# A change to a kernel

A Trainium2 kernel in Tile for eight cores. Each change is traced through the code before it is run; then its result is given, and at the end why.

## The inputs

From the reference program:

~~~python
kernel_name = 'mk_decoder_preln_d1_seqx_r4_97a3f2'
~~~

The reference program's inputs, by name, type and shape, before any split over the cores:

~~~text
x: bfloat16 [32, 112, 256]
ctx_1024: bfloat16 [32, 375, 256]
L0_attn_wq: bfloat16 [256, 8, 128]
L0_attn_wk: bfloat16 [256, 8, 128]
L0_attn_wv: bfloat16 [256, 8, 128]
L0_attn_wo: bfloat16 [8, 128, 256]
L0_ffn_w1: bfloat16 [1024, 256]
L0_ffn_b1: bfloat16 [1024]
L0_ffn_w2: bfloat16 [256, 1024]
L0_ffn_b2: bfloat16 [256]
~~~

## The kernel

This version passes the check below.

~~~python
import ml_dtypes
import numpy as np
import concourse.bass as bass
from concourse import mybir
BF = mybir.dt.bfloat16
F16 = mybir.dt.float16
F32 = mybir.dt.float32
I32 = mybir.dt.int32
ACT = mybir.ActivationFunctionType
ALU = mybir.AluOpType
AX = mybir.AxisListType
PSUM = bass.MemoryType.PSUM
NB, T, M, H, D, F = 4, 112, 256, 8, 128, 1024
SCHEDULE = (
    "7k 26a 27a 25a 29a 28a 30a 51b 52a 3k 0c 1a 31b 168c 97a 32a 239a 98a 240a 2b 1k 100a 169c 3a 101a 241a 33a "
    "242a 34a 102a 99a 265b 105a 122a 123c 170c 171a 193b 35a 4a 5c 103a 194a 106a 37a 172a 264b 243a 112a 7c 104a "
    "38a 41a 173b 6c 113a 108a 174a 36c 42a 43a 39a 114a 44a 109a 138a 115a 47a 185a 116a 45c 118a 183a 117a 176a "
    "175a 119c 121c 40a 177a 110a 67a 184a 46b 48c 180a 377a 186a 50c 107b 378b 344a 188a 49a 178a 311a 244a 111b "
    "53a 14a 245a 54b 11a 312b 55b 187b 247a 182b 246a 56b 120b 8a 254a 57b 190a 248a 58b 9b 65a 124a 345b 59b 125b "
    "60b 126b 192a 249c 61b 10a 256a 255a 127b 62b 17a 68a 128b 63a 129b 191b 130b 257a 64a 209a 66a 15b 195a 410a "
    "253c 258b 259b 18b 262c 196b 16a 261c 411b 197b 69a 131b 198b 132b 199b 133b 139a 200b 201b 202b 19a 12b 134a "
    "203b 250a 263c 204a 179b 70a 207a 20a 210a 205a 266a 71a 208a 135a 278a 267b 74a 136a 13a 189b 268b 181a 140a "
    "75a 269b 72a 137a 206a 76a 23a 270b 251b 73a 280a 143a 77a 24b 271b 80a 141a 211a 144a 81a 78a 142a 272b 260a "
    "145a 79a 82a 273b 6k 212a 146a 252b 274b 214a 83a 147a 213a 21a 281b 216a 215a 148a 84a 279b 275c 217a 86a 1k "
    "22a 151a 85a 276a 87a 1k 218a 277a 88a 152a 90a 149a 89b 282a 219a 150a 153a 91a 220a 222a 221b 154a 92a 283a "
    "157a 223a 94b 93b 284b 224a 228a 155a 287a 158a 95b 156a 285a 225a 159a 1k 96b 288a 161a 226a 286a 313b 3k "
    "227a 289a 162a 314b 290a 229a 163a 315b 160b 232a 316a 293a 230a 233a 165b 317d 294a 164b 318d 234a 291a 295a "
    "231b 166b 292a 296a 235b 319a 236b 310a 297a 167b 237b 298a 320a 346b 299a 321a 238b 303a 347b 300a 1k 348b "
    "322a 379b 349a 301a 304b 323a 380b 302a 381b 350a 351a 305a 382a 324a 352a 306a 307b 353a 383c 325a 340b 354a "
    "384c 326a 308b 327a 355a 329a 328a 385a 356a 309b 386b 330b 412a 387a 331c 357a 1k 388a 413a 332a 358b 373b "
    "389a 414a 333a 415a 359b 334a 390a 360b 416b 362b 391b 361a 417b 335b 336a 406b 418a 392b 363a 337a 341a 338b "
    "395a 393b 419a 364a 394a 420a 339b 365a 396b 421a 342a 366a 397c 422a 343a 398a 423a 368d 443a 399a 439b 367a "
    "424b 371d 445a 425b 400d 426b 428a 369a 427a 444a 401c 402d 372d 370a 374a 429b 404c 430c 375a 403d 447a 405c "
    "431a 376a 407a 446a 432a 448a 408a 433a 409a 449a 453a 434a 435a 450a 436a 440a 437a 454a 438a 441a 455a 451a "
    "442a 458a 452a 457a 460a 459a 456a 462a 461a "
)
SLOTS = (
    "01023145200341510602112230345364212516405327141123240011401153020403150041012240753641304225524161145206371642"
    "003006215130150213230420131534601103543220163520103424351263150014023514026130511450322412531061303024352"
)
def input_shard_spec():
    every = ("core_a", "core_b", "hbm")
    return {
        "x": (every, None, None),
        "ctx_1024": (every, None, None),
        "L0_ffn_w1": (every, None),
        "L0_ffn_w2": (None, every),
    }
def _pack(parts):
    where, at = {}, 0
    for k, v in parts.items():
        where[k] = (at, v.shape[1])
        at += v.shape[1]
    return np.concatenate(list(parts.values()), axis=1).astype(ml_dtypes.bfloat16), where
def _consts():
    pos = np.arange(T, dtype=np.float64)
    fr = 2500.0 ** (-np.arange(64, dtype=np.float64) / 64)
    rad = (pos[None, :] * fr[:, None]).astype(np.float32)
    cos = np.tile(np.cos(rad), (2, 1))
    sin = np.tile(np.sin(rad), (2, 1))
    i = np.arange(128)
    blk = np.zeros((128, 2), np.float32)
    blk[:64, 0] = 1
    blk[64:, 1] = 1
    tri, put = np.zeros((128, 56), np.float32), np.zeros((128, 2, T), np.float32)
    for r in (0, 64):
        tri[r:r + 56] = np.where(i[None, :56] > i[:56, None], np.float32(-1e30), np.float32(0))
        tri[r + 56] = -1e30
        for k in range(56):
            put[r + k, 0, k] = put[r + k, 1, 56 + k] = 1
        put[r + 56, 1, 0:56] = 1
    first = {"eye": np.eye(128, dtype=np.float32), "blk": blk}
    one = {
        "cos": cos,
        "sin": np.concatenate([sin, -sin], axis=1),
        "tri": tri,
        "put": put.reshape(128, -1),
    }
    bs = np.zeros((128, 4, T), np.float32)
    for c in range(4):
        bs[c, c] = 1
    bs[32] = 1
    two = {"bsel": bs.reshape(128, -1), "ones": np.ones((128, 128), np.float32)}
    return _pack(first), _pack(one), _pack(two)
class Op:
    def __init__(self, engs, fn, r, w, b):
        self.engs, self.fn, self.r, self.w, self.b = engs, fn, list(r), list(w), b
        self.deps, self.users = set(), set()
        self.eng = self.lead = None
class Buf:
    def __init__(self, make, res=None):
        self.make, self.res, self.tile, self.ops, self.held, self.slot = make, res, None, 0, False, 0
    def __call__(self):
        if self.tile is None:
            self.tile = self.make(self.slot) if self.res else self.make()
        return self.tile
class Plan:
    def __init__(self, limits):
        self.ops, self.last_w, self.readers, self.limits, self.at = [], {}, {}, dict(limits), {}
    def ready(self, key, t):
        self.at[key] = t
    def add(self, b, engs, fn, r=(), w=(), lead=None):
        o = Op(engs, fn, r, w, b)
        o.lead = lead
        for k in o.r + o.w:
            if k in self.last_w:
                o.deps.add(self.last_w[k])
        for k in o.w:
            o.deps.update(self.readers.get(k, ()))
        o.deps.discard(o)
        for k in o.r:
            self.readers.setdefault(k, []).append(o)
        for k in o.w:
            self.last_w[k] = o
            self.readers[k] = []
        o.bufs = list(dict.fromkeys(k[0] if isinstance(k, tuple) else k for k in o.r + o.w))
        o.bufs = [k for k in o.bufs if isinstance(k, Buf) and k.res]
        for k in o.bufs:
            k.ops += 1
        for d in o.deps:
            d.users.add(o)
        o.t0 = max([self.at.get(k, 0.0) for k in o.r] + [0.0])
        self.ops.append(o)
        return o
def dve(n, rate=1.0, ptr=0):
    return 65 + n / (0.96 * rate) + 61 * ptr
def act(n, psum=True, ptr=0):
    return (51 if psum else 93) + n / 1.2 + 93 * ptr
def pl2(n):
    return 60 + 1.98 * n
def pl1(n):
    return 1.04 * n
def pe(k, n):
    return k * max(30.0, n * 0.513)
def kernel(tc, ins, outs):
    nc = tc.nc
    out = outs[0]
    (tab0, where0), (tab1, where1), (tab2, where2) = _consts()
    ctab0 = nc.inline_tensor(tab0)
    ctab1 = nc.inline_tensor(tab1)
    ctab2 = nc.inline_tensor(tab2)
    mm = nc.tensor.matmul
    limits = {"p": 7, "eo": 4, "sq": 3, "AB": 8, "QK": 3, "rx": 2, "P": 6, "PT": 4, "OT": 4, "V": 8, "row": 6, "g4": 2,
              "hq": 4}
    with (
        tc.tile_pool(name="cst", bufs=1) as cst,
        tc.tile_pool(name="wk", bufs=1) as wk,
        tc.tile_pool(name="ps", bufs=1, space=PSUM) as ps,
    ):
        plan = Plan(limits)
        add = plan.add
        def const(shape, dt, name):
            return cst.tile(shape, dt, name=name)
        def bank(shape, dt=F32):
            return Buf(lambda i: ps.tile(shape, dt, tag="p%d" % i, name="p"), "p")
        def bank2(shape, dt=F32):
            return Buf(lambda i: ps.tile(shape, dt, tag="pp%d" % i, name="pp"), "pp")
        def buf(tag, shape, dt=BF):
            return Buf(lambda i: wk.tile(shape, dt, tag="%s%d" % (tag, i), name=tag), tag)
        def own(name, shape, dt=F32):
            return Buf(lambda: cst.tile(shape, dt, name=name))
        def copy(e, dst, src):
            {"dve": nc.vector.tensor_copy, "act": nc.scalar.copy, "pool": nc.gpsimd.tensor_copy}[e](dst, src)
        def V(e):
            return nc.vector if e == "dve" else nc.gpsimd
        x = const([T, NB, M], BF, "x")
        nc.sync.dma_start(out=x[:, 0], in_=ins["x"][0])
        ct0, ct1 = const([128, tab0.shape[1]], BF, "ct0"), const([128, tab1.shape[1]], BF, "ct1")
        nc.scalar.dma_start(out=ct0[:], in_=ctab0[:, :])
        raw, wf = {}, const([128, 512], BF, "wf")
        for k in ("wk", "wq", "wv"):
            raw[k] = const([128, 2, H, D], BF, "raw_" + k)
        cx, wo = const([125, NB, 3, M], BF, "cx"), const([128, H, M], BF, "wo")
        raw["b1"], raw["b2"] = const([4, 2, 128], BF, "raw_b1"), const([1, M], BF, "raw_b2")
        ct2 = const([128, tab2.shape[1]], BF, "ct2")
        for k, dst, src in (
            ("wk", raw["wk"][:, :, 0:4], ins["L0_attn_wk"].rearrange("(c p) h d -> p c h d", c=2)[:, :, 0:4]),
            ("x", x[:, 1:NB], ins["x"][1:NB].rearrange("b t m -> t b m")),
            ("wk", raw["wk"][:, :, 4:8], ins["L0_attn_wk"].rearrange("(c p) h d -> p c h d", c=2)[:, :, 4:8]),
            ("t1", ct1[:], ctab1[:, :]),
            ("wq", raw["wq"][:, :, 0:4], ins["L0_attn_wq"].rearrange("(c p) h d -> p c h d", c=2)[:, :, 0:4]),
            ("wq", raw["wq"][:, :, 4:8], ins["L0_attn_wq"].rearrange("(c p) h d -> p c h d", c=2)[:, :, 4:8]),
            ("wf", wf[:, 0:256], ins["L0_ffn_w1"][:, :]),
            ("wf", wf[:, 256:512].rearrange("p (c f) -> p c f", c=2), ins["L0_ffn_w2"].rearrange("(c p) f -> p c f", p=128)),
            ("wv", raw["wv"][:], ins["L0_attn_wv"].rearrange("(c p) h d -> p c h d", c=2)),
            ("t2", ct2[:], ctab2[:, :]),
            ("cx", cx[:], ins["ctx_1024"].rearrange("b (c p) m -> p b c m", p=125)),
            ("wo", wo[:], ins["L0_attn_wo"].rearrange("h d m -> d h m")),
            ("b1", raw["b1"][:], ins["L0_ffn_b1"].rearrange("(g c p) -> c g p", g=2, c=4)),
            ("b2", raw["b2"][:], ins["L0_ffn_b2"].rearrange("(o m) -> o m", o=1)),
        ):
            nc.sync.dma_start(out=dst, in_=src)
        for k, t in (("x0", 2370), ("t0", 2920), ("wk0", 3660), ("x", 4180), ("wk1", 4970), ("t1", 5430), ("wq0", 6230), ("wq1", 7020), ("wf", 7600),
                     ("wv", 9000), ("t2", 9500), ("cx", 11900), ("wo", 13500), ("b1", 13600), ("b2", 13700)):
            plan.ready(k, t)
        wv = raw["wv"][:].rearrange("p c h d -> p c (h d)")
        def C(name, rows=128):
            t, w_ = (ct0, where0) if name in where0 else (ct1, where1) if name in where1 else (ct2, where2)
            a, w = w_[name]
            return t[0:rows, a:a + w]
        eye = C("eye")
        eyeT = eye[0:T, 0:T]
        cosb = C("cos").unsqueeze(1).broadcast_to([128, 8, T])
        sinb = C("sin").rearrange("p (e t) -> p e t", e=2).unsqueeze(1).broadcast_to([128, 4, 2, T])
        tri, put = C("tri").unsqueeze(1).broadcast_to([128, 4, 56]), C("put").rearrange("p (k t) -> p k t", k=2)
        blk, bsel, ones = C("blk"), C("bsel"), C("ones")
        nhalf = const([128, 1], F32, "nhalf")
        nc.vector.memset(nhalf[:], -0.5)
        n128 = const([128, T], BF, "n128")
        nc.vector.memset(n128[:], -128.0)
        zero = const([128, 256], BF, "zero")
        nc.gpsimd.memset(zero[:], 0.0)
        spare = ps.tile([128, 256], F32, tag="spare", name="spare")
        def idle(n):
            for _ in range(n):
                mm(spare[:], zero[:, 0:128], zero[:], start=True, stop=True)
        b1r = const([128, 2, 128], BF, "b1r")
        nc.vector.memset(b1r[:], 0.0)
        nc.vector.memset(b1r[32:33], 128.0)
        perm = {}
        for k in ("wk", "wq"):
            perm[k] = const([128, 2, 2, H, 64], BF, k + "p")
            for u in range(2):
                for e_ in range(2):
                    def f(e, k=k, e_=e_, u=u):
                        copy(e, perm[k][:, :, e_, u * 4:u * 4 + 4], raw[k][:, :, u * 4:u * 4 + 4, e_ * 64:(e_ + 1) * 64])
                    add(0, {"dve": 198, "act": act(512, False), "pool": pl1(512)}, f, [k + str(u)], [(k + "p", u, e_)])
        wmine = const([128, 512], BF, "wmine")
        wall = const([128, 8, 512], BF, "wall")
        def quant(dst, dkey, src, skey, n, shape, back):
            big = False
            a = buf("big", shape) if big else own("qa" + skey, shape, BF)
            f = buf("big", shape, F16) if big else own("qf" + skey, shape, F16)
            add(1, {"dve": dve(n, 4)}, lambda e: nc.vector.tensor_scalar(a()[:], src, -2.0, 127.0 / 64, ALU.max, ALU.min),
                [skey], [a])
            for s, d, dk, v1, v2 in ((a, f, f, 64.0, 1536.0), (f, dst, dkey, -1536.0, back)):
                o0, o1 = (ALU.mult, ALU.add) if d is f else (ALU.add, ALU.mult)
                def g(e, s=s, d=d, v1=v1, v2=v2, o0=o0, o1=o1):
                    V(e).tensor_scalar(d()[:] if isinstance(d, Buf) else d, s()[:], v1, v2, o0, o1)
                add(1, {"dve": dve(n, 4), "pool": 150 + 0.85 * n}, g, [s], [dk])
        wq_ = own("wfq", [128, 512], BF)
        quant(wq_, wq_, wf[:], "wf", 512, [128, 512], 1.0 / 64)
        quant(b1r[0:4], "b1r", raw["b1"][:], "b1", 256, [4, 2, 128], 0.25)
        b2q = own("b2q", [1, M], BF)
        quant(b2q, b2q, raw["b2"][:], "b2", 256, [1, M], 0.25)
        pw = bank([128, 4, 128], BF)
        def f(e):
            for k in range(4):
                nc.tensor.transpose(pw()[:, k, :], wq_()[:, k * 128:(k + 1) * 128], eye)
        add(0, {"pe": pe(4, 128)}, f, [wq_, "t0"], [pw])
        add(0, {"dve": 331, "act": 478}, lambda e: copy(e, wmine[:], pw()[:].rearrange("p k f -> p (k f)")), [pw], ["wmine"])
        net = {}
        def f(e):
            net["w"] = net["cc"].remote_dma_broadcast_einops(wall[:], wmine[:], remote_sem=net["cc"].sems[2 * NB],
                                                             repeat="R p f -> S p R f")
        add(0, {"pool": 60}, f, ["wmine"], ["wsent"])
        add(0, {"net": 2950}, lambda e: net["cc"].wait_inc(net["cc"].sems[2 * NB], net["w"], acquire=[wall[:]]),
            ["wsent"], ["wall"])
        pc, corr = bank([T, M]), own("corr", [T, M])
        def f(e):
            for c in range(8):
                mm(pc()[:], n128[:], wall[:, c, 256:512], start=(c == 0), stop=False)
            mm(pc()[:], ones[0:1, 0:T], b2q()[:], start=False, stop=True)
        add(1, {"pe": pe(9, 256)}, f, ["wall", b2q, "t2"], [pc])
        def f(e):
            if e == "act":
                nc.scalar.activation(corr()[:], pc()[:], ACT.Copy, scale=1.0 / 16)
            else:
                nc.vector.tensor_scalar(corr()[:], pc()[:], 1.0 / 16, None, ALU.mult)
        add(1, {"dve": 331, "act": 264}, f, [pc], [corr])
        pb, b1c = bank([128, 2, 4]), own("b1c", [128, 2, 4])
        def f(e):
            for g_ in range(2):
                mm(pb()[:, g_, :], b1r[:, g_, :], bsel.rearrange("p (c t) -> p c t", c=4)[:, :, 0], start=True, stop=True)
        add(1, {"pe": pe(2, 112)}, f, ["b1r", "t2"], [pb])
        add(1, {"dve": 75, "act": 70}, lambda e: copy(e, b1c()[:], pb()[:]), [pb], [b1c])
        mine = [const([T, M], BF, "mine%d" % b) for b in range(NB)]
        every = {(b, hf): const([(64, 48)[hf], 8, M], BF, "every%d%d" % (b, hf)) for b in range(NB) for hf in range(2)}
        eye16 = const([T, T], F16, "eye16")
        low16, one16 = const([T, 128], F16, "low16"), const([T, 2, T], F16, "one16")
        nc.gpsimd.memset(low16[:], 0.0)
        nc.gpsimd.memset(low16[0:1], -1536.0)
        nc.gpsimd.memset(one16[:], 1.0)
        add(1, {"dve": 95, "pool": 220}, lambda e: V(e).tensor_scalar(eye16[:], eyeT, 16.0, 0.0, ALU.mult, ALU.add), ["t0"], ["eye16"])
        def transposed(b, dst, src):
            p = bank([128, 2, T], BF)
            def f(e):
                for c in range(2):
                    nc.tensor.transpose(p()[:, c, :], src()[:, c * 128:(c + 1) * 128], eyeT)
            add(b, {"pe": pe(2, T)}, f, [src, "t0"], [p])
            add(b, {"dve": 181, "act": 238}, lambda e: copy(e, dst()[:], p()[:]), [p], [dst])
        def stats(b, tag, xin, xkey):
            st, mv, ve = own("st%s%d" % (tag, b), [T, 6]), own("mv%s%d" % (tag, b), [T, 2]), own("ve%s%d" % (tag, b), [T, 1])
            junk = buf("row", [T, M])
            def f(e):
                if e == "act":
                    nc.scalar.activation(junk()[:], xin(), ACT.Copy, accum_out=st()[:, 0:1])
                    nc.scalar.activation(junk()[:], xin(), ACT.Square, accum_out=st()[:, 1:2])
                else:
                    nc.vector.bn_stats(st()[:], xin())
            lead = add(b, {"dve": 335, "dve2": 335, "act": 2 * (act(256, False) + 93)}, f, [xkey], [st, junk])
            def f(e):
                if e != "pool":
                    nc.vector.bn_aggr(mv()[:], st()[:])
                    return
                mean, a = mv()[:, 0:1], st()
                nc.gpsimd.tensor_scalar(mean, a[:, 0:1], 1.0 / M, 0.0, ALU.mult, ALU.add)
                nc.gpsimd.tensor_tensor(a[:, 2:3], mean, a[:, 0:1], ALU.mult)
                nc.gpsimd.tensor_tensor(a[:, 3:4], a[:, 1:2], a[:, 2:3], ALU.subtract)
                nc.gpsimd.tensor_scalar(ve()[:], a[:, 3:4], 1.0 / M, 1e-5, ALU.mult, ALU.add)
            add(b, {"dve": 75, "dve2": 75, "pool": 900}, f, [st], [mv, ve], lead=lead)
            def f(e):
                if e != "sp":
                    V(e).tensor_scalar(ve()[:], mv()[:, 1:2], 1.0, 1e-5, ALU.mult, ALU.add)
            add(b, {"dve": 69, "pool": 151, "sp": 0}, f, [mv], [ve], lead=lead)
            return mv, ve
        def rsqrt(b, tag, ve):
            rs = own("rs%s%d" % (tag, b), [T, 1])
            add(b, {"pool": 505}, lambda e: nc.gpsimd.tensor_tensor(rs()[:], ve()[:], nhalf[0:T], ALU.pow), [ve], [rs])
            return rs
        def batch(b):
            xk = "x" if b else "x0"
            mv, ve = stats(b, "a", lambda: x[:, b, :], xk)
            xc = buf("row", [T, M])
            add(b, {"dve": 196}, lambda e: nc.vector.tensor_scalar(xc()[:], x[:, b, :], mv()[:, 0:1], None, ALU.subtract),
                [xk, mv], [xc])
            xT = own("xT%d" % b, [128, 2, T], BF)
            transposed(b, xT, xc)
            rot, sqs, leads = {}, {}, {}
            for nm in ("wk", "wq"):
                eo, sq = buf("eo", [128, 4, 2, T]), buf("sq", [128, 4, 2, T])
                A, B = buf("AB", [128, 4, 2, T]), buf("AB", [128, 4, 2, T])
                lead = None
                for u in range(2):
                    p = bank([128, 2, 2, T])
                    def f(e, p=p, u=u, nm=nm):
                        for pp in range(2):
                            pr = u * 2 + pp
                            for e_ in range(2):
                                for c in range(2):
                                    mm(p()[:, pp, e_, :],
                                       perm[nm][:, c, e_, 2 * pr:2 * pr + 2, :].rearrange("p h d -> p (h d)"),
                                       xT()[:, c, :], start=(c == 0), stop=(c == 1))
                    add(b, {"pe": pe(8, T)}, f, [xT, (nm + "p", u, 0), (nm + "p", u, 1)], [p])
                    o = add(b, {"act": act(448), "dve": dve(448)}, lambda e, p=p, eo=eo, u=u: copy(e, eo()[:, 2 * u:2 * u + 2], p()[:]),
                            [p], [(eo, u)], lead=lead)
                    lead = lead or o
                ek = [(eo, 0), (eo, 1)]
                def f(e, eo=eo, sq=sq):
                    if e == "act":
                        nc.scalar.square(sq()[:], eo()[:])
                    else:
                        V(e).tensor_tensor(sq()[:], eo()[:], eo()[:], ALU.mult)
                add(b, {"act": act(896, False), "dve": 535, "pool": 1831}, f, ek, [sq])
                two = {"dve": 535, "pool": 1831}
                add(b, two, lambda e, A=A, eo=eo: V(e).tensor_tensor(
                    A()[:].rearrange("p a e t -> p (a e) t"), eo()[:].rearrange("p a e t -> p (a e) t"), cosb, ALU.mult),
                    ek + ["t1"], [A])
                add(b, two, lambda e, B=B, eo=eo: V(e).tensor_tensor(B()[:], eo()[:], sinb, ALU.mult), ek + ["t1"], [B])
                if nm == "wk":
                    add(b, two, lambda e, A=A, B=B: V(e).tensor_tensor(A()[:], A()[:], B()[:, :, ::-1, :], ALU.add), [B], [A])
                rot[nm], sqs[nm] = (A, B), sq
                def f(e, sq=sq):
                    if e != "sp":
                        V(e).tensor_tensor(sq()[:, :, 0], sq()[:, :, 0], sq()[:, :, 1], ALU.add)
                leads[nm] = add(b, {"dve": 298, "pool": 947, "sp": 0}, f, [], [sq])
            (Qa, Qb), Ak = rot["wq"], rot["wk"][0]
            ss = bank([T, 2, H])
            for n, w in ((1, "wk"), (0, "wq")):
                def f(e, n=n, w=w):
                    both = e == "pe3"
                    for pr in range(4):
                        for e_ in range(2 if both else 1):
                            mm(ss()[:, n, 2 * pr:2 * pr + 2], sqs[w]()[:, pr, e_, :], blk, start=(e_ == 0),
                               stop=(e_ == 1 or not both))
                add(b, {"pe": 4 * 57, "pe2": 4 * 57, "pe3": 8 * 57}, f, [sqs[w], "t0"], [(ss, n)], lead=leads[w])
            xs, ep = own("xs%d" % b, [T, 17]), own("ep%d" % b, [T, 1])
            y, t = own("y%d" % b, [T, 17]), own("t%d" % b, [T, 17])
            y2 = own("y2%d" % b, [T, 17])
            ts, stt = nc.vector.tensor_scalar, nc.vector.scalar_tensor_tensor
            add(b, {"dve": 69, "pool": 151}, lambda e: V(e).tensor_scalar(ep()[:], ve()[:], 128e-6, 0.0, ALU.mult, ALU.add),
                [ve], [ep])
            add(b, {"dve": 75, "pool": 160, "act": 100}, lambda e: copy(e, xs()[:, 16:17], ve()[:]), [ve], [(xs, 1)])
            add(b, {"dve": 142}, lambda e: ts(xs()[:, 0:16], ss()[:].rearrange("p a h -> p (a h)"), ep()[:], None, ALU.add),
                [(ss, 0), (ss, 1), ep], [(xs, 0)])
            steps = [
                (78, lambda: ts(y()[:].bitcast(I32), xs()[:].bitcast(I32), 1, None, ALU.logical_shift_right)),
                (78, lambda: ts(y()[:].bitcast(I32), y()[:].bitcast(I32), -1.0, float(0x5F3759DF), ALU.mult, ALU.add)),
            ]
            for it in range(2):
                d = (y, y2)[it]
                steps += [
                    (86, lambda: nc.vector.tensor_tensor(t()[:], y()[:], y()[:], ALU.mult)),
                    (86, lambda: stt(t()[:], t()[:], -0.5, xs()[:], ALU.mult, ALU.mult)),
                    (86, lambda d=d: stt(d()[:], t()[:], 1.5, y()[:], ALU.add, ALU.mult)),
                ]
            lead = None
            for k, (c, do) in enumerate(steps):
                def f(e, k=k, do=do):
                    if e == "dve":
                        do()
                    elif e == "pool":
                        nc.gpsimd.tensor_tensor(y2()[:], xs()[:], nhalf[0:T].broadcast_to([T, 17]), ALU.pow)
                o = add(b, {"pool": 3052, "dve": c} if k == 0 else {"sp": 0, "dve": c}, f, [(xs, 0), (xs, 1)], [y, t, y2], lead=lead)
                lead = lead or o
            rx, rr = buf("rx", [T, H, 64]), bank([128, 4, T], BF)
            add(b, {"act": 520, "dve": 335, "pool": 600}, lambda e: copy(
                e, rx()[:], y2()[:, 8:16].unsqueeze(2).broadcast_to([T, H, 64])), [y2], [rx])
            def f(e):
                for pr in range(4):
                    nc.tensor.transpose(rr()[:, pr, :], rx()[:, 2 * pr:2 * pr + 2, :].rearrange("p h d -> p (h d)"), eyeT)
            add(b, {"pe": pe(4, T)}, f, [rx, "t0"], [rr])
            K = buf("QK", [128, 4, 2, T])
            add(b, {"dve": 535}, lambda e: V(e).tensor_tensor(
                K()[:], Ak()[:], rr()[:].unsqueeze(2).broadcast_to([128, 4, 2, T]), ALU.mult), [Ak, rr], [K])
            Vt = [buf("V", [T, 4, D]) for _ in range(2)]
            for hf in range(2):
                p = bank([T, 512])
                def f(e, p=p, hf=hf):
                    for c in range(2):
                        mm(p()[:], xT()[:, c, :], wv[:, c, hf * 512:(hf + 1) * 512], start=(c == 0), stop=(c == 1))
                add(b, {"pe": pe(2, 512)}, f, [xT, "wv"], [p])
                def f(e, p=p, hf=hf):
                    d = Vt[hf]()[:].rearrange("p h d -> p (h d)")
                    if e == "act":
                        nc.scalar.activation(d, p()[:], ACT.Copy, scale=y2()[:, 16:17])
                    else:
                        nc.vector.tensor_scalar(d, p()[:], y2()[:, 16:17], None, ALU.mult)
                add(b, {"act": act(512, True, 1), "dve": dve(512, 1, 1)}, f, [p, y2], [Vt[hf]])
            nm, bias = [[own("%s%d%d" % (k, b, par), [T, 4]) for par in range(2)] for k in ("nm", "bias")]
            sm, ri = [[own("%s%d%d" % (k, b, par), [T, 4]) for par in range(2)] for k in ("sm", "ri")]
            P = [buf("P", [T, 4, T]) for _ in range(2)]
            bk = [bank([T, 4, T]) for _ in range(2)]
            def f(e):
                for hf in range(2):
                    for par in range(2):
                        r = slice(par * 64, par * 64 + 64)
                        mm(bk[par]()[:, :, hf * 56:hf * 56 + 56], put[r, hf, :], tri[r], start=(hf == 0), stop=False)
                for pr in range(4):
                    for e_ in range(2):
                        for q, eq in ((Qa, e_), (Qb, 1 - e_)):
                            for par in range(2):
                                r0 = par * 64
                                mm(bk[par]()[:, pr, :], q()[r0:r0 + 64, pr, eq, :], K()[r0:r0 + 64, pr, e_, :], start=False,
                                   stop=(pr == 3 and e_ == 1 and q is Qb))
            add(b, {"pe": pe(2, 224) + pe(16, T) + 220}, f, [Qa, Qb, K, "t1"], bk)
            for par in range(2):
                add(b, {"dve": dve(448)}, lambda e, par=par: nc.vector.tensor_reduce(
                    nm[par]()[:], bk[par]()[:], AX.X, ALU.max, negate=True), [bk[par]],
                    [nm[par]])
                add(b, {"dve": 75, "pool": 159}, lambda e, par=par: V(e).tensor_tensor(
                    bias[par]()[:], nm[par]()[:], y2()[:, 0:8].rearrange("p (a b) -> p b a", b=2)[:, par], ALU.mult),
                    [nm[par], y2], [bias[par]])
            for par in range(2):
                for pr in range(4):
                    add(b, {"act": 424}, lambda e, par=par, pr=pr: nc.scalar.activation(
                        P[par]()[:, pr, :], bk[par]()[:, pr, :], ACT.Exp, bias=bias[par]()[:, pr:pr + 1],
                        scale=y2()[:, 2 * pr + par:2 * pr + par + 1], accum_out=sm[par]()[:, pr:pr + 1]),
                        [bias[par], bk[par], y2], [(P[par], pr), (sm[par], pr), "exp%d" % b])
                add(b, {"dve": 94}, lambda e, par=par: nc.vector.reciprocal(ri[par]()[:], sm[par]()[:]),
                    [(sm[par], pr) for pr in range(4)], [ri[par]])
                add(b, {"pool": 889, "dve": 531}, lambda e, par=par: V(e).tensor_tensor(
                    P[par]()[:], P[par]()[:], ri[par]()[:].unsqueeze(2).broadcast_to([T, 4, T]), ALU.mult),
                    [ri[par]], [(P[par], pr) for pr in range(4)])
            OT = [buf("OT", [128, 4, T]) for _ in range(2)]
            for par in range(2):
                p, PT = bank([T, 4, T], BF), buf("PT", [T, 4, T])
                def f(e, p=p, par=par):
                    for pr in range(4):
                        nc.tensor.transpose(p()[:, pr, :], P[par]()[:, pr, :], eyeT)
                add(b, {"pe": pe(4, T)}, f, [(P[par], pr) for pr in range(4)] + ["t0"], [p])
                add(b, {"dve": 298, "act": 424}, lambda e, p=p, PT=PT: copy(e, PT()[:], p()[:]), [p], [PT])
                p = bank([128, 4, T])
                def f(e, p=p, par=par, PT=PT):
                    for k in range(4):
                        mm(p()[:, k, :], Vt[k // 2]()[:, (2 * k + par) % 4, :], PT()[:, k, :], start=True, stop=True)
                add(b, {"pe": pe(4, T)}, f, [PT] + Vt, [p])
                add(b, {"act": act(448), "dve": dve(448)}, lambda e, p=p, par=par: copy(e, OT[par]()[:], p()[:]), [p], [OT[par]])
            po = bank([T, M])
            lead = None
            for par in range(2):
                def f(e, par=par):
                    if e == "pe" and par == 0:
                        mm(po()[:], eyeT, x[:, b, :], start=True, stop=False)
                    for k in range(4):
                        mm(po()[:], OT[par]()[:, k, :], wo[:, 2 * k + par, :], start=(e != "pe" and par + k == 0),
                           stop=(par == 1 and k == 3))
                o = add(b, {"pe": pe(5 - par, 256), "pe2": pe(4, 256)}, f, [OT[par], "wo", xk, "t0"], [po], lead=lead)
                lead = lead or o
            x1 = own("x1%d" % b, [T, M])
            def f(e):
                if e == "act":
                    nc.scalar.copy(x1()[:], po()[:])
                else:
                    stt(x1()[:], po()[:], 1.0, x[:, b, :], ALU.mult, ALU.add)
            add(b, {"act": 264, "dve": 335}, f, [po, xk], [x1], lead=lead)
            return x1
        def rest(b, x1):
            ts, stt = nc.vector.tensor_scalar, nc.vector.scalar_tensor_tensor
            pcx = bank([128, 2, 3, 128], BF)
            cT = own("cT%d" % b, [128, 2, 3, 125], BF)
            def f(e):
                for hc in range(2):
                    for c in range(3):
                        nc.tensor.transpose(pcx()[:, hc, c, 0:125], cx[:, b, c, hc * 128:(hc + 1) * 128],
                                            eye[0:125, 0:125])
            add(b, {"pe": pe(6, 128)}, f, ["cx", "t0"], [pcx])
            add(b, {"dve": 455, "act": 676}, lambda e: copy(e, cT()[:], pcx()[:, :, :, 0:125]), [pcx], [cT])
            mv2, ve2 = stats(b, "b", lambda: x1()[:], x1)
            rs2 = rsqrt(b, "b", ve2)
            xn, xnT = buf("row", [T, M]), buf("row", [128, 2, T])
            nb = own("nb%d" % b, [T, 1])
            def f(e):
                if e != "sp":
                    V(e).tensor_scalar(nb()[:], rs2()[:], mv2()[:, 0:1], -1.0, ALU.mult, ALU.mult)
            lead = add(b, {"sp": 0, "dve": 130, "pool": 250, "pool2": 250}, f, [mv2, rs2], [nb])
            def f(e):
                if e == "dve":
                    nc.vector.tensor_scalar(xn()[:], x1()[:], mv2()[:, 0:1], rs2()[:], ALU.subtract, ALU.mult)
                elif e == "pool":
                    nc.gpsimd.tensor_scalar(xn()[:], x1()[:], rs2()[:], nb()[:], ALU.mult, ALU.add)
                else:
                    nc.scalar.activation(xn()[:], x1()[:], ACT.Identity, scale=rs2()[:], bias=nb()[:])
            add(b, {"dve": 384, "act": act(256, False, 2), "act2": act(256, False, 2), "pool": 527}, f, [x1, mv2, rs2, nb], [xn],
                lead=lead)
            transposed(b, xnT, xn)
            ph = bank([125, 3, T])
            def f(e):
                for c in range(3):
                    for hc in range(2):
                        mm(ph()[:, c, :], cT()[:, hc, c, :], xnT()[:, hc, :], start=(hc == 0), stop=(hc == 1))
            add(b, {"pe": pe(6, T)}, f, [cT, xnT], [ph])
            g = buf("g4", [125, 3, T])
            add(b, {"act": 331}, lambda e: nc.scalar.activation(g()[:], ph()[:], ACT.Gelu_apprx_tanh), [ph, "gelu"], [g])
            p = bank([T, M])
            def f(e, p=p):
                for c in range(3):
                    mm(p()[:], g()[:, c, :], cx[:, b, c, :], start=(c == 0), stop=(c == 2))
            add(b, {"pe": pe(3, 256)}, f, [g, "cx"], [p])
            x2 = own("x2%d" % b, [T, M])
            add(b, {"dve": 335}, lambda e, p=p: stt(x2()[:], p()[:], 1.0, x1()[:], ALU.mult, ALU.add), [p, x1], [x2])
            mv3, ve3 = stats(b, "c", lambda: x2()[:], x2)
            rs3 = rsqrt(b, "c", ve3)
            nmean, fb = own("nmean%d" % b, [T, 1]), own("fb%d" % b, [T, 1])
            add(b, {"dve": 69, "pool": 151}, lambda e: V(e).tensor_scalar(nmean()[:], mv3()[:, 0:1], -1.0, 0.0, ALU.mult,
                                                                          ALU.add), [mv3], [nmean])
            add(b, {"dve": 130, "pool": 250}, lambda e: V(e).tensor_scalar(fb()[:], rs3()[:], nmean()[:], 96.0, ALU.mult, ALU.add),
                [rs3, nmean], [fb])
            xf, xqT = buf("row", [T, M], F16), buf("row", [128, 2, T])
            def f(e):
                if e == "act":
                    nc.scalar.activation(xf()[:], x2()[:], ACT.Identity, scale=rs3()[:], bias=fb()[:])
                else:
                    V(e).tensor_scalar(xf()[:], x2()[:], rs3()[:], fb()[:], ALU.mult, ALU.add)
            add(b, {"dve": 323, "act": act(256, False, 2), "pool": 527}, f, [x2, rs3, fb], [xf])
            pq = bank([128, 2, T])
            def f(e):
                mm(pq()[:], low16[:], one16[:], start=True, stop=False)
                for c in range(2):
                    mm(pq()[:, c, :], xf()[:, c * 128:(c + 1) * 128], eye16[:], start=False, stop=(c == 1))
            add(b, {"pe": pe(4, T)}, f, [xf, "eye16"], [pq])
            add(b, {"dve": dve(224)}, lambda e: ts(xqT()[:], pq()[:], -128.0, 127.0, ALU.max, ALU.min), [pq], [xqT])
            hq, ph1 = [buf("hq", [128, 4, T]) for _ in range(2)], [bank([128, 512]) for _ in range(2)]
            leads = []
            for g_ in range(2):
                def f(e, g_=g_):
                    biased = e in ("pe", "pe2")
                    if biased:
                        mm(ph1[g_]()[:, 0:4 * T], b1r[:, g_, :], bsel, start=True, stop=False)
                    for c in range(4):
                        for ic in range(2):
                            mm(ph1[g_]()[:, c * T:(c + 1) * T], wall[:, g_ * 4 + c, ic * 128:(ic + 1) * 128], xqT()[:, ic, :],
                               start=(not biased and ic == 0), stop=(ic == 1 and (c == 3 or not biased)))
                full, bare = pe(1, 448) + pe(8, T), pe(8, T)
                leads.append(add(b, {"pe": full, "pe2": full, "pe3": bare, "pe4": bare}, f, [xqT, "wall", "b1r", "t2"],
                                 [ph1[g_]]))
            for g_ in range(2):
                def f(e, g_=g_):
                    src, dst = ph1[g_]()[:, 0:4 * T], hq[g_]()[:]
                    flat = dst.rearrange("p c t -> p (c t)")
                    if e == "dve":
                        ts(flat, src, 128.0, 255.0, ALU.max, ALU.min)
                    elif e == "act":
                        nc.scalar.copy(flat, src)
                    elif e == "dve2":
                        nc.vector.tensor_tensor(dst, src.rearrange("p (c t) -> p c t", c=4),
                                                b1c()[:, g_].unsqueeze(2).broadcast_to([128, 4, T]), ALU.add)
                    else:
                        for c in range(4):
                            nc.scalar.activation(dst[:, c], src[:, c * T:(c + 1) * T], ACT.Identity, bias=b1c()[:, g_, c:c + 1])
                add(b, {"dve": dve(448), "act": act(448), "dve2": dve(448), "act2": 4 * act(T, True, 1)}, f,
                    [ph1[g_], b1c], [hq[g_]], lead=leads[g_])
                def f(e, g_=g_):
                    if e != "sp":
                        h_ = hq[g_]()[:]
                        ts(h_, h_, 128.0, 255.0, ALU.max, ALU.min)
                add(b, {"sp": 0, "dve": dve(448, 4), "dve2": dve(448, 4), "dve3": dve(448, 4)}, f, [], [hq[g_]], lead=leads[g_])
            x2c = own("x2c%d" % b, [T, M])
            add(b, {"dve": 331, "pool": 567}, lambda e: V(e).tensor_tensor(x2c()[:], x2()[:], corr()[:], ALU.add), [x2, corr],
                [x2c])
            p = bank([T, M])
            for g_ in range(2):
                def f(e, p=p, g_=g_):
                    for c in range(g_ * 4, g_ * 4 + 4):
                        mm(p()[:], hq[g_]()[:, c - g_ * 4, :], wall[:, c, 256:512], start=(c == 0), stop=(c == 7))
                add(b, {"pe": pe(4, 256)}, f, [hq[g_], "wall"], [p])
            add(b, {"dve": 335}, lambda e, p=p: stt(mine[b][:], p()[:], 1.0 / 16, x2c()[:], ALU.mult, ALU.add), [p, x2c],
                ["mine%d" % b])
        x1s = [batch(b) for b in range(NB)]
        tiny = const([1, 1], F32, "tiny")
        nc.vector.memset(tiny[:], 0.0)
        add(1, {"act": 1400}, lambda e: nc.scalar.activation(tiny[:], tiny[:], ACT.Gelu_apprx_tanh), ["exp%d" % b for b in range(NB)],
            ["gelu"])
        for b in range(NB):
            rest(b, x1s[b])
        with tc.collective(replica_groups=[list(range(8))], shared_outs=[e[:] for e in every.values()] + [wall[:]],
                           sems=2 * NB + 1) as cc:
            net["cc"] = cc
            incs, sent = {}, []
            for b in range(NB):
                def f(e, b=b):
                    for hf in range(2):
                        r = slice(hf * 64, (64, T)[hf])
                        sent.append((b, hf))
                        incs[b, hf] = cc.remote_dma_broadcast_einops(every[b, hf][:], mine[b][r], remote_sem=cc.sems[b * 2 + hf],
                                                                     repeat="R p f -> S p R f")
                add(b, {"pool": 120}, f, ["mine%d" % b], ["sent%d" % b])
                for hf in range(2):
                    add(b, {"net": 650}, lambda e: None, ["sent%d" % b], ["there%d%d" % (b, hf)])
                for hf in range(2):
                    add(b, {"net": 700}, lambda e: None, ["there%d%d" % (b, hf)], ["stored%d%d" % (b, hf)])
            order, slots = [], iter(SLOTS)
            for word in SCHEDULE.split():
                if word[-1] == "k":
                    order.append(Op({"pe": 0}, lambda e, n=int(word[:-1]): idle(n), (), (), 0))
                    continue
                o = plan.ops[int(word[:-1])]
                o.eng = list(o.engs)["abcd".index(word[-1])]
                order.append(o)
                for k in o.bufs:
                    if not k.held:
                        k.held, k.slot = True, int(next(slots))
            with tc.manual_schedule():
                for o in order:
                    o.fn(o.eng)
            for k in sent:
                cc.wait_inc(cc.sems[k[0] * 2 + k[1]], incs[k], acquire=[every[k][:]])
        for b, hf in sent:
            nc.sync.dma_start(out=out.rearrange("(r b) t m -> b t r m", b=NB)[b, hf * 64:(64, T)[hf]], in_=every[b, hf][:])
~~~

## The check

Each version is built for the chip and then run in the instruction-level simulator with its race detector on. The run must end, and the outputs must be finite and agree with the reference within bounds. A version can fail by a data race, a semaphore race, a deadlock, NaN or inf, wrong values, a read of memory that it has not written, or a refusal by the build. The simulator fills memory that was never written with NaN and refuses most reads of bytes that still belong to an earlier tile. Tile gives a tile its slot at its first write; tiles of one tag take their slots in the order in which the code first writes them, while other ready work may be reordered; a deadlock over slots is found when the kernel is built.

## Change 1, to the kernel above

~~~diff
--- before.py
+++ after.py
@@ -2,6 +2,7 @@
 import numpy as np
 import concourse.bass as bass
 from concourse import mybir
+from concourse.libnrt import ArmIdentity, fabric_of
 BF = mybir.dt.bfloat16
 F16 = mybir.dt.float16
 F32 = mybir.dt.float32
@@ -126,6 +127,8 @@
     return 65 + n / (0.96 * rate) + 61 * ptr
 def act(n, psum=True, ptr=0):
     return (51 if psum else 93) + n / 1.2 + 93 * ptr
+def engines(a, to):
+    return fabric_of(None).reachable_engines(a.rid, int(a.se_id), to.rid, int(to.se_id))
 def pl2(n):
     return 60 + 1.98 * n
 def pl1(n):
@@ -251,10 +254,10 @@
         add(0, {"dve": 331, "act": 478}, lambda e: copy(e, wmine[:], pw()[:].rearrange("p k f -> p (k f)")), [pw], ["wmine"])
         net = {}
         def f(e):
-            net["w"] = net["cc"].remote_dma_broadcast_einops(wall[:], wmine[:], remote_sem=net["cc"].sems[2 * NB],
+            net["w"] = net["cc"].remote_dma_broadcast_einops(wall[:], wmine[:], remote_sem=net["cc"].sems[NB],
                                                              repeat="R p f -> S p R f")
         add(0, {"pool": 60}, f, ["wmine"], ["wsent"])
-        add(0, {"net": 2950}, lambda e: net["cc"].wait_inc(net["cc"].sems[2 * NB], net["w"], acquire=[wall[:]]),
+        add(0, {"net": 2950}, lambda e: net["cc"].wait_inc(net["cc"].sems[NB], net["w"], acquire=[wall[:]]),
             ["wsent"], ["wall"])
         pc, corr = bank([T, M]), own("corr", [T, M])
         def f(e):
@@ -275,7 +278,7 @@
         add(1, {"pe": pe(2, 112)}, f, ["b1r", "t2"], [pb])
         add(1, {"dve": 75, "act": 70}, lambda e: copy(e, b1c()[:], pb()[:]), [pb], [b1c])
         mine = [const([T, M], BF, "mine%d" % b) for b in range(NB)]
-        every = {(b, hf): const([(64, 48)[hf], 8, M], BF, "every%d%d" % (b, hf)) for b in range(NB) for hf in range(2)}
+        every = [const([T, 8, M], BF, "every%d" % b) for b in range(NB)]
         eye16 = const([T, T], F16, "eye16")
         low16, one16 = const([T, 128], F16, "low16"), const([T, 2, T], F16, "one16")
         nc.gpsimd.memset(low16[:], 0.0)
@@ -613,17 +616,22 @@
             ["gelu"])
         for b in range(NB):
             rest(b, x1s[b])
-        with tc.collective(replica_groups=[list(range(8))], shared_outs=[e[:] for e in every.values()] + [wall[:]],
-                           sems=2 * NB + 1) as cc:
+        with tc.collective(replica_groups=[list(range(8))], shared_outs=[e[:] for e in every] + [wall[:]],
+                           sems=NB + 1) as cc:
             net["cc"] = cc
-            incs, sent = {}, []
+            sent = []
+            at = {a.logical: a.pa for a in (ArmIdentity(k, n=128) for k in range(128))}
             for b in range(NB):
                 def f(e, b=b):
-                    for hf in range(2):
-                        r = slice(hf * 64, (64, T)[hf])
-                        sent.append((b, hf))
-                        incs[b, hf] = cc.remote_dma_broadcast_einops(every[b, hf][:], mine[b][r], remote_sem=cc.sems[b * 2 + hf],
-                                                                     repeat="R p f -> S p R f")
+                    sent.append(b)
+                    for arm in tc.SwitchCoreId([mybir.EngineType.Pool], n=128):
+                        me = arm.logical % 8
+                        to = at[arm.logical - me]
+                        cc.remote_dma(every[b][:, me, :], mine[b][:], remote_sem=cc.sems[b], pid=to.pnc, routing_id=to.rid,
+                                      dma_engine_mask=engines(arm.pa, to))
+                        if me == 0:
+                            cc.wait_inc(cc.sems[b], sum(engines(at[arm.logical + r], to).bit_count() for r in range(8)),
+                                        acquire=[every[b][:]])
                 add(b, {"pool": 120}, f, ["mine%d" % b], ["sent%d" % b])
                 for hf in range(2):
                     add(b, {"net": 650}, lambda e: None, ["sent%d" % b], ["there%d%d" % (b, hf)])
@@ -643,7 +651,6 @@
             with tc.manual_schedule():
                 for o in order:
                     o.fn(o.eng)
-            for k in sent:
-                cc.wait_inc(cc.sems[k[0] * 2 + k[1]], incs[k], acquire=[every[k][:]])
-        for b, hf in sent:
-            nc.sync.dma_start(out=out.rearrange("(r b) t m -> b t r m", b=NB)[b, hf * 64:(64, T)[hf]], in_=every[b, hf][:])
+        for arm in tc.SwitchCoreId([mybir.EngineType.SP], n=128):
+            for b in sent if arm.logical % 8 == 0 else ():
+                nc.sync.dma_start(out=out.rearrange("(r b) t m -> b t r m", b=NB)[b], in_=every[b][:])
~~~

### Trace

1. The diff, hunk by hunk.
 - An import of `ArmIdentity, fabric_of`.
 - A helper `engines(a, to)` that returns an engine mask between two cores.
 - The weight broadcast moves from `cc.sems[2 * NB]` (index 8) to `cc.sems[NB]` (index 4), at the send and at the wait.
 - `every` turns from eight half tiles into four tiles `[112, 8, 256]` BF.
 - The collective gets the five shared tensors and `sems=NB + 1` = 5.
 - The send ops use one `remote_dma` per core to the first core of its group, plus a wait on that core.
 - The waits after the manual schedule go away, and the output DMA runs only where `arm.logical % 8 == 0`.

2. Semaphore indices. `NB` is 4, so the indices are 0..4. Batches use `cc.sems[b]`, b = 0..3, and the weights use `cc.sems[NB]` = 4. `sems=NB + 1` allocates exactly 5. No index is shared between weights and batches, and both weight lines moved together.

3. Space. Before, `every` held eight tiles of 8·256·2 = 4096 bytes per partition, 32 KiB; now four tiles, 16 KiB. Fewer partitions in a tile saved no space before, so SBUF use drops by 16 KiB.

4. Shapes of the send. The source is `mine[b][:]`, [112, 256]; the destination `every[b][:, me, :]` is [112, 256] at byte offset me·512 in each row. For me = 0 that is bytes 0..511, for me = 3 bytes 1536..2047, for me = 7 bytes 3584..4095. The eight senders write disjoint bytes and together fill the tile, so no two remote writes overlap. Both sides take partitions from dim 0.

5. Who is the destination? `to = at[arm.logical - me]`. For logical 0, `me` = 0 and `to` is core 0, a send to itself. For logical 3, `to` is core 0. For logical 7, the same. For arm 8, `to` is 8, a new group. Arm 127 has `me` = 7 and `to` = 120. `at` has keys for all logical ids if the 128 identities map one to one, so the lookup succeeds. `pid=to.pnc` and `routing_id=to.rid` come from that identity. The classes' bodies are not printed.

6. Does the wait count match the increments? A sender uses `dma_engine_mask=engines(arm.pa, to)`. The receiver sums `engines(at[arm.logical + r], to).bit_count()` for r = 0..7. In the receiver's arm `to` is itself, and `at[arm.logical + r]` is sender r, so each term is the popcount of exactly the mask that sender r passes. The Trainium skill's DMA page says a participating engine's last descriptor posts a strongly ordered +1 after that engine's data. If every masked engine posts one, the total is met only when all eight blocks have landed. This rests on one increment per masked engine; the builder lines that fix it are left out.

7. Can the wait be met early? `cc.sems[b]` gets one DMA from each of eight cores, and the threshold is the full sum. No subset reaches it, and no second wait with a smaller value exists. Batches b and b+1 use different semaphores, so one batch's increments cannot fill another's count. The early passing that the DMA page warns of, with two DMAs filling one counter, needs an intermediate threshold, and there is none here.

8. Does the new wait on Pool block anything for ever? Sends are plan ops 443, 448, 453 and 458 (five ops per batch at the end of the plan), and the schedule has `443a`, `448a`, `453a`, `458a` in that order. On the receiver, the send comes first in its arm and the wait second, so its own block is already issued. The other seven cores take arms without the wait. Their sends depend on their own `mine%d` and on `wall`, of which the receiver sent its own share in op `wsent` long before `443a`. The receiver's Pool then stalls for the slowest core, after which it goes on to `448a`. No core waits for something that the stalled Pool has yet to send: its last outgoing dependency for others was the weights. It costs time and forms no cycle.

9. Removed waits. The loop `for k in sent: cc.wait_inc(...)` covered eight pairs. The new wait in each receiver arm carries `acquire=[every[b][:]]`, so the later reading DMA on SP has a recorded producer. On the seven other cores no one waits, and no one reads `every` there: the output loop is `for b in sent if arm.logical % 8 == 0 else ()`. An unwritten `every` is therefore not read on them.

10. `sent`. It is appended once per batch before the loop over arms, giving four entries in order 0..3. The output loop then makes four DMAs. `out.rearrange("(r b) t m -> b t r m", b=NB)[b]` is [112, 8, 256], matching `every[b][:]`. Element (t, r, m) goes to row r·4 + b, the layout of the former halves joined. The last dim is contiguous.

11. Source lifetime. Each `mine[b]` is a `const` tile of its own and has one writer, op `["mine%d" % b]`, which precedes the send. Nothing overwrites it afterwards, so an unfinished remote read cannot meet a later write.

12. Output on the other cores. Before, each core stored the whole result; now seven cores of a group leave their `out` unwritten. If the check reads those copies it meets NaN. Whether it compares one copy or all eight is not in the printed lines. This is the main open risk, and the deliberate restriction in the code does not settle it.

13. Control flow inside `manual_schedule`. The arms name only Pool, the engine of the `sent` op, and the final switch names only SP, which issues the output DMA. Nothing printed forbids a switch there, and nothing confirms it.

14. Weighing. Indices, shapes, ordering and progress close on printed lines; the count rests on one increment per masked engine (step 6). What else remains open are the unwritten copies of `out` (an E if read) and a refusal of the arms by the builder (an H). The riskiest new access is the SP read of `every[b][:]`, closed by the `wait_inc` with the sum over eight masks and its `acquire`. The forecast is a pass, with moderate confidence.

Verdict before the run: it passes the check (chance of passing: 62 in 100).

### Result

The version passed the check.

## Why change 1 passed

A near version read memory that it had not written, or went out of bounds:

~~~text
concourse.bass_interp.WorkerFailure: Worker process crashed during simulation: 2 (exit code 1), 3 (exit code 1), 4 (exit code 1), 5 (exit code 1), 6 (exit code 1), 7 (exit code 1), 8 (exit code 1)
Worker 2 raised RuntimeError: Attempt to read data for sbuf tensor every0_152 (id: 30) accessed memory that's uninitialized
(The other workers' errors are in this exception's `raised`, and on stderr.)
~~~

From that version to this one:

~~~diff
--- before.py
+++ after.py
@@ -652,4 +652,5 @@
                 for o in order:
                     o.fn(o.eng)
-        for b in sent:
-            nc.sync.dma_start(out=out.rearrange("(r b) t m -> b t r m", b=NB)[b], in_=every[b][:])
+        for arm in tc.SwitchCoreId([mybir.EngineType.SP], n=128):
+            for b in sent if arm.logical % 8 == 0 else ():
+                nc.sync.dma_start(out=out.rearrange("(r b) t m -> b t r m", b=NB)[b], in_=every[b][:])
~~~

Only the core with `me == 0` receives anything in `every`. Each arm sends to `at[arm.logical - me]`, so on the seven other cores of a group no line writes that tile. The easiest place to break is the output DMA, which reads `every[b][:]`; the line that holds it is `for b in sent if arm.logical % 8 == 0 else ()`, inside `tc.SwitchCoreId([mybir.EngineType.SP], n=128)`.

The near version ran `for b in sent:` on every core. Workers 2 to 8 crashed, seven of eight, worker 2 at `every0_152` with "accessed memory that's uninitialized". Worker 1 is not listed; it is likely the receiver. In the earlier kernel the broadcasts filled `every` on all cores, so each could read it.

On the receiver the read must also wait for eight senders. `cc.wait_inc` executes nothing itself: it declares the sum of the eight `bit_count()` terms, and later accesses of the `acquire` buffer wait for it. The read of `every[b]` stands after the Pool switch of its batch has joined, so it waits for the largest announced total, the receiver's. The deciding rules are the check's on unwritten memory, shown by the message, and the tool's on `wait_inc`.

On a chip. No chip run of this version is shown, and a pass in the simulator leaves that open.

The trace in hindsight. The forecast was right. Steps 9 and 10 decided it: no other core reads `every`, and the receiver's read is held through `acquire`.

Step 8 is false in "The receiver's Pool then stalls for the slowest core". The wait executes nothing by default and holds no engine, so Pool goes straight on, and the later accesses of `every[b]` wait. Its "It costs time" falls with the stall. Its conclusion of no cycle stands.

Step 6 rested on left-out builder lines for one increment per masked engine; the pass agrees with the sum. Step 12's doubt about unwritten `out` on seven cores is settled: the check accepts it. Step 13's doubt about a switch inside `tc.manual_schedule()` is settled too: it builds.

To carry over. When a broadcast to all cores becomes a gather onto one, list every later read of the destination and check that it runs only on the core that receives. Check also that the declared count sums all senders and acquires the buffer read.
